# Overlapping the boundaries between the three matmul passes: per-bank completion, interleaved evacuation and transposes, earlier first loads, and peeled stationary and normalisation work

A Trainium2 kernel in raw Bass, reviewed for correctness before it was run.

## The reference

~~~python
import numpy as np
import jax
import jax.numpy as jnp
def _softmax(x, axis=-1):
    return jax.nn.softmax(x, axis=axis)
def _gelu(x):
    return jax.nn.gelu(x, approximate=True)
def _silu(x):
    return jax.nn.silu(x)
def _sigmoid(x):
    return jax.nn.sigmoid(x)
def _layernorm(x, axis=-1, eps=1e-05):
    m = jnp.mean(x, axis=axis, keepdims=True)
    v = jnp.var(x, axis=axis, keepdims=True)
    return (x - m) / jnp.sqrt(v + eps)
def _scatter_add(tgt, idx, src, axis=0):
    return tgt.at[idx].add(src)
def _segment_sum(src, seg, n):
    return jax.ops.segment_sum(src, seg, n)
kernel_name = 'mk_adj_resnorm_d2_adj_r2_0d8848'
def setup_inputs(seed: int=0):
    np.random.seed(seed)
    _w = jnp.asarray
    def _rec_inputs():
        import jax
        import jax.numpy as jnp
        _gk = jax.random.key(seed)
        x = -0.0005207 + 1.001 * jax.random.normal(jax.random.fold_in(_gk, 1), (4096, 128), jnp.float32)
        _a = jax.random.bernoulli(jax.random.fold_in(_gk, 2), 0.00195312, (4096, 4096))
        _a = jnp.logical_or(_a, jnp.swapaxes(_a, -1, -2))
        _a = jnp.logical_or(_a, jnp.eye(4096, dtype=bool))
        _af = _a.astype(jnp.float32)
        _af = _af * jax.random.uniform(jax.random.fold_in(_gk, 3), (4096, 4096), jnp.float32, 0.05, 5.41998)
        adj = _af
        return (x, adj)
    x, adj = _rec_inputs()
    def _L0_gnn_setup():
        import jax, jax.numpy as jnp
        import numpy as np
        N = 4096
        C = 128
        key = jax.random.key(seed)
        k1, k2, k3 = jax.random.split(key, 3)
        x = jax.random.normal(k1, (N, C), dtype=jnp.float32)
        evals = jax.random.uniform(k2, (N,), dtype=jnp.float32)
        evecs = jax.random.normal(k3, (N, N), dtype=jnp.float32)
        t = jnp.ones((1,), dtype=jnp.float32)
        return {'x': x, 'evals': evals, 'evecs': evecs, 't': t}
    _L0_gnn_all = _L0_gnn_setup()
    _L0_gnn_in = {k: v for k, v in _L0_gnn_all.items() if k in ('evals', 't')}
    del _L0_gnn_all
    def _L1_gnn_setup():
        import jax, jax.numpy as jnp
        import numpy as np
        N = 4096
        F_IN = 128
        F_OUT = 128
        key = jax.random.key(seed)
        k1, k2, k3, k4 = jax.random.split(key, 4)
        x = jax.random.normal(k1, (N, F_IN), dtype=jnp.float32)
        adj = jax.random.uniform(k2, (N, N), dtype=jnp.float32)
        bound = 1.0 / np.sqrt(F_IN)
        W = jax.random.uniform(k3, (F_OUT, F_IN), minval=-bound, maxval=bound, dtype=jnp.float32)
        b = jax.random.uniform(k4, (F_OUT,), minval=-bound, maxval=bound, dtype=jnp.float32)
        return {'x': x, 'adj': adj, 'W': W, 'b': b}
    _L1_gnn_all = _L1_gnn_setup()
    _L1_gnn_in = {k: v for k, v in _L1_gnn_all.items() if k in ('W', 'b')}
    del _L1_gnn_all
    return {'x': x, 'adj': adj, 'L0_gnn_evals': _L0_gnn_in['evals'], 'L0_gnn_t': _L0_gnn_in['t'], 'L1_gnn_W': _L1_gnn_in['W'], 'L1_gnn_b': _L1_gnn_in['b']}
def reference(x, adj, L0_gnn_evals, L0_gnn_t, L1_gnn_W, L1_gnn_b):
    import jax
    import jax.numpy as jnp
    def _L0_gnn_ref(x, evals, evecs, t):
        import jax, jax.numpy as jnp
        import numpy as np
        N = 4096
        C = 128
        t_eff = jnp.clip(t[0], 1e-08, None)
        x_spec = jnp.einsum('nk,nc->kc', evecs, x)
        coefs = jnp.exp(-evals * t_eff)[:, None]
        out = jnp.einsum('nk,kc->nc', evecs, coefs * x_spec)
        return out
    def _L1_gnn_ref(x, adj, W, b):
        import jax, jax.numpy as jnp
        import numpy as np
        N = 4096
        F_IN = 128
        F_OUT = 128
        rowsum = adj.sum(axis=1)
        d_inv_sqrt = jnp.power(rowsum, -0.5)
        d_inv_sqrt = jnp.where(jnp.isinf(d_inv_sqrt), 0.0, d_inv_sqrt)
        adj_norm = d_inv_sqrt[:, None] * adj * d_inv_sqrt[None, :]
        h = adj_norm @ x
        return h @ W.T + b
    x = _layernorm(x + _L0_gnn_ref(x, L0_gnn_evals, adj, L0_gnn_t), axis=-1)
    x = _layernorm(x + _L1_gnn_ref(x, adj, L1_gnn_W, L1_gnn_b), axis=-1)
    return x
_drawn_inputs = setup_inputs
def setup_inputs(seed=0):
    import zlib
    import numpy as np
    out = dict(_drawn_inputs(seed))
    spreads = {}
    factors = {}
    for name, (base, spread) in spreads.items():
        noise = np.random.default_rng([zlib.crc32(name.encode()), seed]).standard_normal(out[name].shape)
        drawn = base * np.exp(spread * noise) if base else spread * noise
        out[name] = jnp.asarray(drawn.astype(out[name].dtype))
    for name, factor in factors.items():
        out[name] = (out[name] * factor).astype(out[name].dtype)
    return out
~~~

## The kernel before

This version passed the check below.

~~~python
import concourse.bass as bass
from concourse import mybir
from contextlib import ExitStack
def spectral_gcn_kernel(
    nc: bass.Bass,
    x: bass.AP,
    adj: bass.AP,
    adj_t: bass.AP,
    evals: bass.AP,
    t: bass.AP,
    w_t: bass.AP,
    b: bass.AP,
    out: bass.AP,
):
    fp32 = mybir.dt.float32
    fp32r = mybir.dt.float32r
    ALU = mybir.AluOpType
    ACT = mybir.ActivationFunctionType
    P = nc.NUM_PARTITIONS
    N, C = x.shape
    TILES = N // P
    BANKS = 8
    BANK = N // BANKS
    GROUP = BANK // P
    GROUPS = TILES // GROUP
    RAW = GROUP
    HALVES = 2
    HALF = N // HALVES
    HALF_BANKS = BANKS // HALVES
    SPLIT = 4
    STAT = GROUP
    EVAC = 2
    EPS = 1e-5
    LAST = TILES * HALVES
    x_v = x.rearrange("(t p) c -> p t c", p=P)
    out_v = out.rearrange("(t p) c -> p t c", p=P)
    ctx = ExitStack()
    with ctx:
        def sb(name, shape, dt=fp32):
            return ctx.enter_context(nc.sbuf_tensor(name, shape, dt))
        def sem(name):
            return ctx.enter_context(nc.semaphore(name))
        raw = [sb(f"raw{s}", [P, N]) for s in range(RAW)]
        high = [sb(f"high{s}", [P, HALF], fp32r) for s in range(SPLIT)]
        low = [sb(f"low{s}", [P, HALF], fp32r) for s in range(SPLIT)]
        stat_high = [sb(f"stat_high{s}", [P, C], fp32r) for s in range(STAT)]
        stat_low = [sb(f"stat_low{s}", [P, C], fp32r) for s in range(STAT)]
        nodes = sb("nodes", [P, TILES, C])
        scaled = sb("scaled", [P, TILES, C])
        evac = [sb(f"evac{s}", [P, BANK]) for s in range(EVAC)]
        result = [sb(f"result{s}", [P, GROUP, C]) for s in range(2)]
        identity = sb("identity", [P, P])
        w_t_sb = sb("w_t_sb", [C, C])
        bias_row = sb("bias_row", [P, C])
        evals_sb = sb("evals_sb", [P, TILES])
        t_sb = sb("t_sb", [P, 1])
        t_eff = sb("t_eff", [P, 1])
        decay = sb("decay", [P, TILES])
        coefs = sb("coefs", [P, TILES])
        row_parts = sb("row_parts", [P, TILES, HALVES])
        row_sum = sb("row_sum", [P, TILES])
        row_zero = sb("row_zero", [P, TILES])
        row_safe = sb("row_safe", [P, TILES])
        row_keep = sb("row_keep", [P, TILES])
        row_pow = sb("row_pow", [P, TILES])
        d_inv = sb("d_inv", [P, TILES])
        minus_half = sb("minus_half", [P, TILES])
        stats = sb("stats", [P, 2, GROUP, 6])
        moments = sb("moments", [P, 2, GROUP, 2])
        var_eps = sb("var_eps", [P, 2, GROUP])
        rstd = sb("rstd", [P, 2, GROUP])
        psum = [ctx.enter_context(nc.psum_tensor(f"bank{k}", [P, BANK], fp32)) for k in range(BANKS)]
        x_loaded = sem("x_loaded")
        small_loaded = sem("small_loaded")
        weights_loaded = sem("weights_loaded")
        raw_loaded = [sem(f"raw_loaded{s}") for s in range(RAW)]
        high_ready = sem("high_ready")
        low_ready = sem("low_ready")
        stat_ready = sem("stat_ready")
        products_done = sem("products_done")
        constants_ready = sem("constants_ready")
        decay_step = sem("decay_step")
        coefs_ready = sem("coefs_ready")
        evacuated = sem("evacuated")
        turned = sem("turned")
        scaled_ready = sem("scaled_ready")
        bank_read = sem("bank_read")
        row_step = sem("row_step")
        row_pow_ready = sem("row_pow_ready")
        d_inv_ready = sem("d_inv_ready")
        norm_step = sem("norm_step")
        var_ready = sem("var_ready")
        rstd_ready = sem("rstd_ready")
        normed = sem("normed")
        bias_added = sem("bias_added")
        result_ready = sem("result_ready")
        stored = [sem(f"stored{s}") for s in range(2)]
        block = ctx.enter_context(nc.Block())
        def first_tile(pas):
            return RAW if pas == 1 else 0
        def raw_round(pas, g):
            return (g + 1, g + 1 + GROUPS, g + 2 * GROUPS)[pas]
        def turn_order(pas):
            return [(k + first_tile(pas + 1) // GROUP) % BANKS for k in range(BANKS)]
        @block.sync
        def _(sp):
            def load(source, pas, g, m, row):
                if not (pas == 0 and isinstance(g, int) and g == 0):
                    sp.wait_ge(low_ready, (g * GROUP + (pas * TILES + m - RAW + 1)) * HALVES)
                sp.dma_start(raw[m][:, :], source[bass.ds(row, P), :]).then_inc(raw_loaded[m], 16)
            for m in range(GROUP):
                load(adj, 0, 0, m, m * P)
            with sp.Fori(1, GROUPS) as g:
                for m in range(GROUP):
                    load(adj, 0, g, m, (g * GROUP + m) * P)
            with sp.Fori(0, GROUPS - 1) as g:
                for m in range(GROUP):
                    load(adj_t, 1, g, m, (g * GROUP + m + RAW) * P)
            for m in range(GROUP):
                load(adj_t, 1, GROUPS - 1, m, m * P)
            with sp.Fori(1, GROUPS) as g:
                for m in range(GROUP):
                    load(adj_t, 2, g, m, (g * GROUP + m) * P)
            for k in range(BANKS):
                sp.wait_ge(result_ready, k + 1)
                sp.dma_start(out_v[:, k * GROUP:(k + 1) * GROUP, :], result[k % 2][:, :, :])\
                    .then_inc(stored[k % 2], 16)
            for s in range(2):
                sp.wait_ge(stored[s], 16 * BANKS // 2)
        @block.scalar
        def _(act):
            act.dma_start(nodes[:, :, :], x_v).then_inc(x_loaded, 16)
            act.dma_start(evals_sb[:, :], evals).then_inc(small_loaded, 16)
            act.dma_start(t_sb[:, :], t.partition_broadcast(P)).then_inc(small_loaded, 16)
            act.dma_start(w_t_sb[:, :], w_t).then_inc(weights_loaded, 16)
            act.dma_start(bias_row[:, :], b.partition_broadcast(P)).then_inc(weights_loaded, 16)
            act.wait_ge(decay_step, 2)
            act.activation(coefs[:, :], decay[:, :], ACT.Exp).then_inc(coefs_ready, 1)
            def split_high(pas, g, m):
                act.wait_ge(raw_loaded[m], 16 * raw_round(pas, g))
                for h in range(HALVES):
                    u = (g * GROUP + (pas * TILES + m)) * HALVES + h
                    slot = (m * HALVES + h) % SPLIT
                    if not (pas == 0 and isinstance(g, int) and g == 0 and m * HALVES + h < SPLIT):
                        act.wait_ge(products_done, u - (SPLIT - 1))
                    piece = raw[m][:, h * HALF:(h + 1) * HALF]
                    if pas == 0:
                        act.activation(high[slot][:, :], piece, ACT.Copy,
                                       accum_out=row_parts[:, bass.ds(g * GROUP + m, 1), h])\
                            .then_inc(high_ready, 1)
                    else:
                        act.activation(high[slot][:, :], piece, ACT.Copy).then_inc(high_ready, 1)
            def evacuate(pas):
                for n, k in enumerate(turn_order(pas)):
                    c = pas * BANKS + n
                    if n == 0:
                        act.wait_ge(products_done, (pas + 1) * LAST)
                    if c >= EVAC:
                        act.wait_ge(turned, c - EVAC + 1)
                    act.activation(evac[c % EVAC][:, :], psum[k][:, :], ACT.Copy).then_inc(evacuated, 1)
            for m in range(GROUP):
                split_high(0, 0, m)
            with act.Fori(1, GROUPS) as g:
                for m in range(GROUP):
                    split_high(0, g, m)
            for pas in (1, 2):
                evacuate(pas - 1)
                with act.Fori(0, GROUPS) as g:
                    for m in range(GROUP):
                        split_high(pas, g, m)
            evacuate(2)
        @block.tensor
        def _(pe):
            def products(pas, g, m, start=False, stop=False):
                pe.wait_ge(stat_ready, g * GROUP + (pas * TILES + m + 1))
                for h in range(HALVES):
                    u = (g * GROUP + (pas * TILES + m)) * HALVES + h
                    slot = (m * HALVES + h) % SPLIT
                    banks = range(h * HALF_BANKS, (h + 1) * HALF_BANKS)
                    pe.wait_ge(high_ready, u + 1)
                    for k in banks:
                        cols = slice((k % HALF_BANKS) * BANK, (k % HALF_BANKS + 1) * BANK)
                        pe.matmul(psum[k][:, :], stat_low[m][:, :], high[slot][:, cols],
                                  start=start, stop=False)
                    for k in banks:
                        cols = slice((k % HALF_BANKS) * BANK, (k % HALF_BANKS + 1) * BANK)
                        pe.matmul(psum[k][:, :], stat_high[m][:, :], high[slot][:, cols],
                                  start=False, stop=False)
                    pe.wait_ge(low_ready, u + 1)
                    for k in banks:
                        cols = slice((k % HALF_BANKS) * BANK, (k % HALF_BANKS + 1) * BANK)
                        mm = pe.matmul(psum[k][:, :], stat_high[m][:, :], low[slot][:, cols],
                                       start=False, stop=stop)
                    mm.then_inc(products_done, 1)
            def turn(pas):
                for n, k in enumerate(turn_order(pas)):
                    c = pas * BANKS + n
                    pe.wait_ge(evacuated, c + 1)
                    for m in range(GROUP):
                        cols = slice(m * P, (m + 1) * P)
                        mm = pe.transpose(psum[k][:, cols], evac[c % EVAC][:, cols], identity[:, :])
                    mm.then_inc(turned, 1)
            pe.wait_ge(constants_ready, 3)
            for pas in range(3):
                if pas:
                    pe.wait_ge(bank_read, pas * BANKS)
                for m in range(GROUP):
                    products(pas, 0, m, start=(m == 0))
                with pe.Fori(1, GROUPS - 1) as g:
                    for m in range(GROUP):
                        products(pas, g, m)
                for m in range(GROUP):
                    products(pas, GROUPS - 1, m, stop=(m == GROUP - 1))
                if pas < 2:
                    turn(pas)
            pe.wait_ge(weights_loaded, 32)
            for k in range(BANKS):
                c = 2 * BANKS + k
                pe.wait_ge(evacuated, c + 1)
                for m in range(GROUP):
                    cols = slice(m * P, (m + 1) * P)
                    mm = pe.matmul(psum[k][:, cols], evac[c % EVAC][:, cols], w_t_sb[:, :],
                                   start=True, stop=True)
                mm.then_inc(turned, 1)
        @block.gpsimd
        def _(pool):
            pool.memset(minus_half[:, :], -0.5).then_inc(constants_ready, 1)
            pool.memset(identity[:, :], 0.0).then_inc(constants_ready, 1)
            pool.wait_ge(constants_ready, 2)
            pool.affine_select(out=identity[:, :], in_=identity[:, :], compare_op=ALU.not_equal, fill=1.0,
                               base=0, pattern=[[-1, P]], channel_multiplier=1)\
                .then_inc(constants_ready, 1)
            def split_stationary(pas, g, m):
                source = nodes if pas == 0 else scaled
                tile = g * GROUP + (m + first_tile(pas))
                q = g * GROUP + (pas * TILES + m)
                if isinstance(tile, int):
                    tile %= TILES
                pool.wait_ge(x_loaded, 16)
                if not (pas == 0 and isinstance(g, int) and g == 0):
                    pool.wait_ge(products_done, (q - (STAT - 1)) * HALVES)
                pool.tensor_copy(stat_high[m][:, :], source[:, bass.ds(tile, 1), :].rearrange("p a c -> p (a c)"))
                pool.drain()
                pool.tensor_tensor(stat_low[m][:, :], source[:, bass.ds(tile, 1), :].rearrange("p a c -> p (a c)"),
                                   stat_high[m][:, :].bitcast(fp32), ALU.subtract).then_inc(stat_ready, 1)
            def rstds(c):
                pool.wait_ge(var_ready, c + 1)
                pool.tensor_tensor(rstd[:, c % 2, :], var_eps[:, c % 2, :], minus_half[:, 0:GROUP], ALU.pow)\
                    .then_inc(rstd_ready, 1)
            pool.wait_ge(x_loaded, 16)
            for m in range(GROUP):
                split_stationary(0, 0, m)
            with pool.Fori(1, GROUPS) as g:
                for m in range(GROUP):
                    split_stationary(0, g, m)
            pool.wait_ge(row_step, 4)
            pool.tensor_tensor(row_pow[:, :], row_safe[:, :], minus_half[:, :], ALU.pow).then_inc(row_pow_ready, 1)
            with pool.Fori(0, GROUPS - 1) as g:
                pool.wait_ge(scaled_ready, g + 1)
                for m in range(GROUP):
                    split_stationary(1, g, m)
            pool.wait_ge(scaled_ready, BANKS)
            for m in range(GROUP):
                split_stationary(1, GROUPS - 1, m)
            for k in range(BANKS):
                rstds(k)
                pool.wait_ge(normed, k + 1)
                if k == 0:
                    pool.wait_ge(d_inv_ready, 1)
                tiles = slice(k * GROUP, (k + 1) * GROUP)
                pool.tensor_tensor(scaled[:, tiles, :], nodes[:, tiles, :],
                                   d_inv[:, tiles].unsqueeze(2).broadcast_to([P, GROUP, C]), ALU.mult)\
                    .then_inc(scaled_ready, 1)
            pool.wait_ge(scaled_ready, 2 * BANKS)
            with pool.Fori(0, GROUPS) as g:
                for m in range(GROUP):
                    split_stationary(2, g, m)
            pool.wait_ge(weights_loaded, 32)
            for tile in range(TILES):
                add = pool.tensor_tensor(nodes[:, tile, :], nodes[:, tile, :], bias_row[:, :], ALU.add)
            add.then_inc(bias_added, 1)
            for k in range(BANKS):
                rstds(BANKS + k)
        @block.vector
        def _(dve):
            dve.wait_ge(small_loaded, 32)
            dve.tensor_scalar(t_eff[:, :], t_sb[:, :], 1e-8, -1.0, ALU.max, ALU.mult).then_inc(decay_step, 1)
            dve.wait_ge(decay_step, 1)
            dve.tensor_scalar(decay[:, :], evals_sb[:, :], t_eff[:, 0:1], None, ALU.mult).then_inc(decay_step, 1)
            def split_low(pas, g, m):
                for h in range(HALVES):
                    u = (g * GROUP + (pas * TILES + m)) * HALVES + h
                    slot = (m * HALVES + h) % SPLIT
                    dve.wait_ge(high_ready, u + 1)
                    dve.tensor_tensor(low[slot][:, :], raw[m][:, h * HALF:(h + 1) * HALF],
                                      high[slot][:, :].bitcast(fp32), ALU.subtract).then_inc(low_ready, 1)
            steps = [0]
            def step_done(instruction):
                instruction.then_inc(norm_step, 1)
                steps[0] += 1
                dve.wait_ge(norm_step, steps[0])
            def normalise(c, rows, to):
                s = c % 2
                for m in range(GROUP):
                    last = dve.bn_stats(stats[:, s, m, :], rows[:, m, :])
                step_done(last)
                for m in range(GROUP):
                    last = dve.bn_aggr(moments[:, s, m, :], stats[:, s, m, :])
                step_done(last)
                dve.tensor_scalar(var_eps[:, s, :], moments[:, s, :, 1], EPS, None, ALU.add)\
                    .then_inc(var_ready, 1)
                dve.wait_ge(rstd_ready, c + 1)
                for m in range(GROUP):
                    last = dve.tensor_scalar(to[:, m, :], rows[:, m, :], moments[:, s, m, 0:1],
                                             rstd[:, s, m:m + 1], ALU.subtract, ALU.mult)
                return last
            def bank(k):
                return psum[k][:, :].rearrange("p (m c) -> p m c", m=GROUP)
            def spread(column, tiles):
                return column[:, tiles].unsqueeze(2).broadcast_to([P, GROUP, C])
            with dve.Fori(0, GROUPS) as g:
                for m in range(GROUP):
                    split_low(0, g, m)
            dve.wait_ge(coefs_ready, 1)
            for n, k in enumerate(turn_order(0)):
                tiles = slice(k * GROUP, (k + 1) * GROUP)
                dve.wait_ge(turned, n + 1)
                last = dve.tensor_tensor(scaled[:, tiles, :], bank(k), spread(coefs, tiles), ALU.mult)
                last.then_inc(scaled_ready, 1)
                dve.wait_ge(scaled_ready, n + 1)
                dve.sem_inc(bank_read, 1)
            dve.tensor_tensor(row_sum[:, :], row_parts[:, :, 0], row_parts[:, :, 1], ALU.add).then_inc(row_step, 1)
            dve.wait_ge(row_step, 1)
            dve.tensor_scalar(row_zero[:, :], row_sum[:, :], 0.0, None, ALU.is_equal).then_inc(row_step, 1)
            dve.tensor_scalar(row_keep[:, :], row_sum[:, :], 0.0, None, ALU.not_equal).then_inc(row_step, 1)
            dve.wait_ge(row_step, 3)
            dve.tensor_tensor(row_safe[:, :], row_sum[:, :], row_zero[:, :], ALU.add).then_inc(row_step, 1)
            with dve.Fori(0, GROUPS) as g:
                for m in range(GROUP):
                    split_low(1, g, m)
            dve.wait_ge(row_pow_ready, 1)
            dve.tensor_tensor(d_inv[:, :], row_pow[:, :], row_keep[:, :], ALU.mult).then_inc(d_inv_ready, 1)
            for k in turn_order(1):
                rows = nodes[:, k * GROUP:(k + 1) * GROUP, :]
                dve.wait_ge(turned, BANKS + k + 1)
                step_done(dve.tensor_tensor(rows, bank(k), rows, ALU.add))
                dve.sem_inc(bank_read, 1)
                normalise(k, rows, rows).then_inc(normed, 1)
            with dve.Fori(0, GROUPS) as g:
                for m in range(GROUP):
                    split_low(2, g, m)
            dve.wait_ge(bias_added, 1)
            for k in range(BANKS):
                tiles = slice(k * GROUP, (k + 1) * GROUP)
                rows = scaled[:, tiles, :]
                dve.wait_ge(turned, 2 * BANKS + k + 1)
                step_done(dve.tensor_tensor(rows, bank(k), spread(d_inv, tiles), ALU.mult))
                step_done(dve.tensor_tensor(rows, rows, nodes[:, tiles, :], ALU.add))
                if k >= 2:
                    dve.wait_ge(stored[k % 2], 16 * (k // 2))
                normalise(BANKS + k, rows, result[k % 2][:, :, :]).then_inc(result_ready, 1)
def kernel(**inputs):
    import numpy as _np
    import concourse.bacc as _bacc
    from concourse import mybir as _mybir
    from concourse.bass_utils import run_bass_kernel_spmd as _run
    x, adj = _np.asarray(inputs["x"]), _np.asarray(inputs["adj"])
    n, c = x.shape
    partitions = 128
    laid_out = {
        "x": x,
        "adj": adj,
        "adj_t": adj.T,
        "evals": _np.asarray(inputs["L0_gnn_evals"]).reshape(n // partitions, partitions).T,
        "t": _np.asarray(inputs["L0_gnn_t"]),
        "w_t": _np.asarray(inputs["L1_gnn_W"]).T,
        "b": _np.asarray(inputs["L1_gnn_b"]),
    }
    nc = _bacc.Bacc("TRN2", target_bir_lowering=False, num_devices=1)
    arrays, args = {}, []
    for name, a in laid_out.items():
        a = _np.ascontiguousarray(a)
        arrays[f"in_{name}_dram"] = a
        args.append(nc.dram_tensor(f"in_{name}_dram", a.shape, _mybir.dt.from_np(a.dtype), kind="ExternalInput").ap())
    args.append(nc.dram_tensor("out_0_dram", (n, c), _mybir.dt.float32, kind="ExternalOutput").ap())
    spectral_gcn_kernel(nc, *args)
    r = _run(nc, [arrays], core_ids=[0])
    return r.results[0]["out_0_dram"]
~~~

## The change

The change shortens the gaps before, between and after the three adjacency passes. The last tile of each pass is multiplied bank by bank, so that ScalarE can evacuate a finished bank and TensorE can turn it two banks later while the remaining banks still accumulate. The next pass's first splits, layer normalisations and row scalings are peeled out of their loops and interleaved with that work. The first x and adj transfers are cut smaller so that the first matmul starts sooner.

~~~diff
--- before.py
+++ after.py
@@ -28,9 +28,11 @@
     HALF = N // HALVES
     HALF_BANKS = BANKS // HALVES
     SPLIT = 4
     STAT = GROUP
-    EVAC = 2
+    EVAC = 3
+    TURN_LAG = 2
+    PEELED = BANKS // GROUP + 1
     EPS = 1e-5
     LAST = TILES * HALVES
     x_v = x.rearrange("(t p) c -> p t c", p=P)
     out_v = out.rearrange("(t p) c -> p t c", p=P)
@@ -70,8 +72,10 @@
         var_eps = sb("var_eps", [P, 2, GROUP])
         rstd = sb("rstd", [P, 2, GROUP])
         psum = [ctx.enter_context(nc.psum_tensor(f"bank{k}", [P, BANK], fp32)) for k in range(BANKS)]
         x_loaded = sem("x_loaded")
+        x_rest_loaded = sem("x_rest_loaded")
+        half_loaded = sem("half_loaded")
         small_loaded = sem("small_loaded")
         weights_loaded = sem("weights_loaded")
         raw_loaded = [sem(f"raw_loaded{s}") for s in range(RAW)]
         high_ready = sem("high_ready")
@@ -80,12 +84,13 @@
         products_done = sem("products_done")
         constants_ready = sem("constants_ready")
         decay_step = sem("decay_step")
         coefs_ready = sem("coefs_ready")
+        bank_done = sem("bank_done")
         evacuated = sem("evacuated")
         turned = sem("turned")
+        bank_read = sem("bank_read")
         scaled_ready = sem("scaled_ready")
-        bank_read = sem("bank_read")
         row_step = sem("row_step")
         row_pow_ready = sem("row_pow_ready")
         d_inv_ready = sem("d_inv_ready")
         norm_step = sem("norm_step")
@@ -100,16 +105,26 @@
             return RAW if pas == 1 else 0
         def raw_round(pas, g):
             return (g + 1, g + 1 + GROUPS, g + 2 * GROUPS)[pas]
         def turn_order(pas):
-            return [(k + first_tile(pas + 1) // GROUP) % BANKS for k in range(BANKS)]
+            first = first_tile(pas + 1) // GROUP
+            return [first] + [k for k in range(BANKS) if k != first]
+        def groups(engine, start, end, body):
+            with engine.Fori(start, end) as g:
+                for m in range(GROUP):
+                    body(g, m)
         @block.sync
         def _(sp):
             def load(source, pas, g, m, row):
                 if not (pas == 0 and isinstance(g, int) and g == 0):
                     sp.wait_ge(low_ready, (g * GROUP + (pas * TILES + m - RAW + 1)) * HALVES)
                 sp.dma_start(raw[m][:, :], source[bass.ds(row, P), :]).then_inc(raw_loaded[m], 16)
-            for m in range(GROUP):
+            sp.dma_start(nodes[:, 0:GROUP, :], x_v[:, 0:GROUP, :]).then_inc(x_loaded, 16)
+            sp.dma_start(raw[0][:, 0:HALF], adj[0:P, 0:HALF]).then_inc(half_loaded, 16)
+            sp.dma_start(raw[0][:, HALF:N], adj[0:P, HALF:N]).then_inc(raw_loaded[0], 16)
+            load(adj, 0, 0, 1, P)
+            sp.dma_start(nodes[:, GROUP:TILES, :], x_v[:, GROUP:TILES, :]).then_inc(x_rest_loaded, 16)
+            for m in range(2, GROUP):
                 load(adj, 0, 0, m, m * P)
             with sp.Fori(1, GROUPS) as g:
                 for m in range(GROUP):
                     load(adj, 0, g, m, (g * GROUP + m) * P)
@@ -128,21 +143,24 @@
             for s in range(2):
                 sp.wait_ge(stored[s], 16 * BANKS // 2)
         @block.scalar
         def _(act):
-            act.dma_start(nodes[:, :, :], x_v).then_inc(x_loaded, 16)
             act.dma_start(evals_sb[:, :], evals).then_inc(small_loaded, 16)
             act.dma_start(t_sb[:, :], t.partition_broadcast(P)).then_inc(small_loaded, 16)
             act.dma_start(w_t_sb[:, :], w_t).then_inc(weights_loaded, 16)
             act.dma_start(bias_row[:, :], b.partition_broadcast(P)).then_inc(weights_loaded, 16)
             act.wait_ge(decay_step, 2)
             act.activation(coefs[:, :], decay[:, :], ACT.Exp).then_inc(coefs_ready, 1)
             def split_high(pas, g, m):
-                act.wait_ge(raw_loaded[m], 16 * raw_round(pas, g))
+                very_first = pas == 0 and isinstance(g, int) and g == 0
                 for h in range(HALVES):
+                    if very_first and m == 0 and h == 0:
+                        act.wait_ge(half_loaded, 16)
+                    else:
+                        act.wait_ge(raw_loaded[m], 16 * raw_round(pas, g))
                     u = (g * GROUP + (pas * TILES + m)) * HALVES + h
                     slot = (m * HALVES + h) % SPLIT
-                    if not (pas == 0 and isinstance(g, int) and g == 0 and m * HALVES + h < SPLIT):
+                    if not (very_first and m * HALVES + h < SPLIT):
                         act.wait_ge(products_done, u - (SPLIT - 1))
                     piece = raw[m][:, h * HALF:(h + 1) * HALF]
                     if pas == 0:
                         act.activation(high[slot][:, :], piece, ACT.Copy,
@@ -152,77 +170,85 @@
                         act.activation(high[slot][:, :], piece, ACT.Copy).then_inc(high_ready, 1)
             def evacuate(pas):
                 for n, k in enumerate(turn_order(pas)):
                     c = pas * BANKS + n
-                    if n == 0:
-                        act.wait_ge(products_done, (pas + 1) * LAST)
+                    act.wait_ge(bank_done, c + 1)
                     if c >= EVAC:
                         act.wait_ge(turned, c - EVAC + 1)
                     act.activation(evac[c % EVAC][:, :], psum[k][:, :], ACT.Copy).then_inc(evacuated, 1)
             for m in range(GROUP):
                 split_high(0, 0, m)
-            with act.Fori(1, GROUPS) as g:
-                for m in range(GROUP):
-                    split_high(0, g, m)
+            groups(act, 1, GROUPS, lambda g, m: split_high(0, g, m))
             for pas in (1, 2):
+                split_high(pas, 0, 0)
                 evacuate(pas - 1)
-                with act.Fori(0, GROUPS) as g:
-                    for m in range(GROUP):
-                        split_high(pas, g, m)
+                for m in range(1, GROUP):
+                    split_high(pas, 0, m)
+                groups(act, 1, GROUPS, lambda g, m: split_high(pas, g, m))
             evacuate(2)
         @block.tensor
         def _(pe):
-            def products(pas, g, m, start=False, stop=False):
+            def product(k, stationary, part, start=False, stop=False):
+                cols = slice((k % HALF_BANKS) * BANK, (k % HALF_BANKS + 1) * BANK)
+                return pe.matmul(psum[k][:, :], stationary[:, :], part[:, cols], start=start, stop=stop)
+            def products(pas, g, m, first=False):
                 pe.wait_ge(stat_ready, g * GROUP + (pas * TILES + m + 1))
                 for h in range(HALVES):
                     u = (g * GROUP + (pas * TILES + m)) * HALVES + h
                     slot = (m * HALVES + h) % SPLIT
                     banks = range(h * HALF_BANKS, (h + 1) * HALF_BANKS)
+                    if first and pas:
+                        pe.wait_ge(bank_read, (pas - 1) * BANKS + (h + 1) * HALF_BANKS)
                     pe.wait_ge(high_ready, u + 1)
                     for k in banks:
-                        cols = slice((k % HALF_BANKS) * BANK, (k % HALF_BANKS + 1) * BANK)
-                        pe.matmul(psum[k][:, :], stat_low[m][:, :], high[slot][:, cols],
-                                  start=start, stop=False)
+                        product(k, stat_low[m], high[slot], start=first)
                     for k in banks:
-                        cols = slice((k % HALF_BANKS) * BANK, (k % HALF_BANKS + 1) * BANK)
-                        pe.matmul(psum[k][:, :], stat_high[m][:, :], high[slot][:, cols],
-                                  start=False, stop=False)
+                        product(k, stat_high[m], high[slot])
                     pe.wait_ge(low_ready, u + 1)
                     for k in banks:
-                        cols = slice((k % HALF_BANKS) * BANK, (k % HALF_BANKS + 1) * BANK)
-                        mm = pe.matmul(psum[k][:, :], stat_high[m][:, :], low[slot][:, cols],
-                                       start=False, stop=stop)
+                        mm = product(k, stat_high[m], low[slot])
                     mm.then_inc(products_done, 1)
-            def turn(pas):
+            def turn(pas, n):
+                k, c = turn_order(pas)[n], pas * BANKS + n
+                pe.wait_ge(evacuated, c + 1)
+                for m in range(GROUP):
+                    cols = slice(m * P, (m + 1) * P)
+                    if pas < 2:
+                        mm = pe.transpose(psum[k][:, cols], evac[c % EVAC][:, cols], identity[:, :])
+                    else:
+                        mm = pe.matmul(psum[k][:, cols], evac[c % EVAC][:, cols], w_t_sb[:, :],
+                                       start=True, stop=True)
+                mm.then_inc(turned, 1)
+            def last_products(pas):
+                m = GROUP - 1
+                pe.wait_ge(stat_ready, (pas + 1) * TILES)
                 for n, k in enumerate(turn_order(pas)):
-                    c = pas * BANKS + n
-                    pe.wait_ge(evacuated, c + 1)
-                    for m in range(GROUP):
-                        cols = slice(m * P, (m + 1) * P)
-                        mm = pe.transpose(psum[k][:, cols], evac[c % EVAC][:, cols], identity[:, :])
-                    mm.then_inc(turned, 1)
+                    h = n // HALF_BANKS
+                    slot = (m * HALVES + h) % SPLIT
+                    u = (pas + 1) * LAST - HALVES + h
+                    if n % HALF_BANKS == 0:
+                        pe.wait_ge(high_ready, u + 1)
+                    product(k, stat_low[m], high[slot])
+                    product(k, stat_high[m], high[slot])
+                    if n % HALF_BANKS == 0:
+                        pe.wait_ge(low_ready, u + 1)
+                    product(k, stat_high[m], low[slot], stop=True).then_inc(bank_done, 1)
+                    if n % HALF_BANKS == HALF_BANKS - 1:
+                        pe.sem_inc(products_done, 1)
+                    if n >= TURN_LAG:
+                        turn(pas, n - TURN_LAG)
+                for n in range(BANKS - TURN_LAG, BANKS):
+                    turn(pas, n)
             pe.wait_ge(constants_ready, 3)
             for pas in range(3):
-                if pas:
-                    pe.wait_ge(bank_read, pas * BANKS)
-                for m in range(GROUP):
-                    products(pas, 0, m, start=(m == 0))
-                with pe.Fori(1, GROUPS - 1) as g:
-                    for m in range(GROUP):
-                        products(pas, g, m)
-                for m in range(GROUP):
-                    products(pas, GROUPS - 1, m, stop=(m == GROUP - 1))
-                if pas < 2:
-                    turn(pas)
-            pe.wait_ge(weights_loaded, 32)
-            for k in range(BANKS):
-                c = 2 * BANKS + k
-                pe.wait_ge(evacuated, c + 1)
-                for m in range(GROUP):
-                    cols = slice(m * P, (m + 1) * P)
-                    mm = pe.matmul(psum[k][:, cols], evac[c % EVAC][:, cols], w_t_sb[:, :],
-                                   start=True, stop=True)
-                mm.then_inc(turned, 1)
+                if pas == 2:
+                    pe.wait_ge(weights_loaded, 32)
+                for m in range(GROUP):
+                    products(pas, 0, m, first=(m == 0))
+                groups(pe, 1, GROUPS - 1, lambda g, m: products(pas, g, m))
+                for m in range(GROUP - 1):
+                    products(pas, GROUPS - 1, m)
+                last_products(pas)
         @block.gpsimd
         def _(pool):
             pool.memset(minus_half[:, :], -0.5).then_inc(constants_ready, 1)
             pool.memset(identity[:, :], 0.0).then_inc(constants_ready, 1)
@@ -235,72 +261,82 @@
                 tile = g * GROUP + (m + first_tile(pas))
                 q = g * GROUP + (pas * TILES + m)
                 if isinstance(tile, int):
                     tile %= TILES
+                rows = source[:, bass.ds(tile, 1), :].rearrange("p a c -> p (a c)")
                 pool.wait_ge(x_loaded, 16)
                 if not (pas == 0 and isinstance(g, int) and g == 0):
                     pool.wait_ge(products_done, (q - (STAT - 1)) * HALVES)
-                pool.tensor_copy(stat_high[m][:, :], source[:, bass.ds(tile, 1), :].rearrange("p a c -> p (a c)"))
+                pool.tensor_copy(stat_high[m][:, :], rows)
                 pool.drain()
-                pool.tensor_tensor(stat_low[m][:, :], source[:, bass.ds(tile, 1), :].rearrange("p a c -> p (a c)"),
-                                   stat_high[m][:, :].bitcast(fp32), ALU.subtract).then_inc(stat_ready, 1)
+                pool.tensor_tensor(stat_low[m][:, :], rows, stat_high[m][:, :].bitcast(fp32), ALU.subtract)\
+                    .then_inc(stat_ready, 1)
             def rstds(c):
                 pool.wait_ge(var_ready, c + 1)
                 pool.tensor_tensor(rstd[:, c % 2, :], var_eps[:, c % 2, :], minus_half[:, 0:GROUP], ALU.pow)\
                     .then_inc(rstd_ready, 1)
-            pool.wait_ge(x_loaded, 16)
-            for m in range(GROUP):
-                split_stationary(0, 0, m)
-            with pool.Fori(1, GROUPS) as g:
-                for m in range(GROUP):
-                    split_stationary(0, g, m)
-            pool.wait_ge(row_step, 4)
-            pool.tensor_tensor(row_pow[:, :], row_safe[:, :], minus_half[:, :], ALU.pow).then_inc(row_pow_ready, 1)
-            with pool.Fori(0, GROUPS - 1) as g:
-                pool.wait_ge(scaled_ready, g + 1)
-                for m in range(GROUP):
-                    split_stationary(1, g, m)
-            pool.wait_ge(scaled_ready, BANKS)
-            for m in range(GROUP):
-                split_stationary(1, GROUPS - 1, m)
-            for k in range(BANKS):
-                rstds(k)
+            def scale_rows(k):
+                tiles = slice(k * GROUP, (k + 1) * GROUP)
                 pool.wait_ge(normed, k + 1)
-                if k == 0:
-                    pool.wait_ge(d_inv_ready, 1)
-                tiles = slice(k * GROUP, (k + 1) * GROUP)
                 pool.tensor_tensor(scaled[:, tiles, :], nodes[:, tiles, :],
                                    d_inv[:, tiles].unsqueeze(2).broadcast_to([P, GROUP, C]), ALU.mult)\
                     .then_inc(scaled_ready, 1)
-            pool.wait_ge(scaled_ready, 2 * BANKS)
-            with pool.Fori(0, GROUPS) as g:
-                for m in range(GROUP):
-                    split_stationary(2, g, m)
+                pool.wait_ge(scaled_ready, k + 1)
+            pool.wait_ge(x_loaded, 16)
+            for m in range(GROUP):
+                split_stationary(0, 0, m)
+            pool.wait_ge(x_rest_loaded, 16)
+            groups(pool, 1, GROUPS, lambda g, m: split_stationary(0, g, m))
+            pool.wait_ge(bank_read, 1)
+            for m in range(GROUP):
+                split_stationary(1, 0, m)
+            pool.wait_ge(row_step, 4)
+            pool.tensor_tensor(row_pow[:, :], row_safe[:, :], minus_half[:, :], ALU.pow).then_inc(row_pow_ready, 1)
+            pool.wait_ge(bank_read, BANKS)
+            groups(pool, 1, GROUPS - 1, lambda g, m: split_stationary(1, g, m))
+            for m in range(GROUP):
+                split_stationary(1, GROUPS - 1, m)
+            pool.wait_ge(d_inv_ready, 1)
+            rstds(0)
+            scale_rows(0)
+            for m in range(GROUP):
+                split_stationary(2, 0, m)
+            for k in range(1, BANKS):
+                rstds(k)
+                scale_rows(k)
+                tile = k + GROUP - 1
+                split_stationary(2, tile // GROUP, tile % GROUP)
+            for tile in range(BANKS + GROUP - 1, PEELED * GROUP):
+                split_stationary(2, tile // GROUP, tile % GROUP)
             pool.wait_ge(weights_loaded, 32)
-            for tile in range(TILES):
-                add = pool.tensor_tensor(nodes[:, tile, :], nodes[:, tile, :], bias_row[:, :], ALU.add)
-            add.then_inc(bias_added, 1)
+            for k in range(BANKS):
+                rows = nodes[:, k * GROUP:(k + 1) * GROUP, :]
+                pool.tensor_tensor(rows, rows, bias_row[:, :].unsqueeze(1).broadcast_to([P, GROUP, C]), ALU.add)\
+                    .then_inc(bias_added, 1)
+            groups(pool, PEELED, GROUPS, lambda g, m: split_stationary(2, g, m))
             for k in range(BANKS):
                 rstds(BANKS + k)
         @block.vector
         def _(dve):
             dve.wait_ge(small_loaded, 32)
             dve.tensor_scalar(t_eff[:, :], t_sb[:, :], 1e-8, -1.0, ALU.max, ALU.mult).then_inc(decay_step, 1)
             dve.wait_ge(decay_step, 1)
             dve.tensor_scalar(decay[:, :], evals_sb[:, :], t_eff[:, 0:1], None, ALU.mult).then_inc(decay_step, 1)
-            def split_low(pas, g, m):
+            def split_low(pas, g, m, h):
+                u = (g * GROUP + (pas * TILES + m)) * HALVES + h
+                slot = (m * HALVES + h) % SPLIT
+                dve.wait_ge(high_ready, u + 1)
+                dve.tensor_tensor(low[slot][:, :], raw[m][:, h * HALF:(h + 1) * HALF],
+                                  high[slot][:, :].bitcast(fp32), ALU.subtract).then_inc(low_ready, 1)
+            def split_tile(pas, g, m):
                 for h in range(HALVES):
-                    u = (g * GROUP + (pas * TILES + m)) * HALVES + h
-                    slot = (m * HALVES + h) % SPLIT
-                    dve.wait_ge(high_ready, u + 1)
-                    dve.tensor_tensor(low[slot][:, :], raw[m][:, h * HALF:(h + 1) * HALF],
-                                      high[slot][:, :].bitcast(fp32), ALU.subtract).then_inc(low_ready, 1)
+                    split_low(pas, g, m, h)
             steps = [0]
             def step_done(instruction):
                 instruction.then_inc(norm_step, 1)
                 steps[0] += 1
                 dve.wait_ge(norm_step, steps[0])
-            def normalise(c, rows, to):
+            def row_stats(c, rows):
                 s = c % 2
                 for m in range(GROUP):
                     last = dve.bn_stats(stats[:, s, m, :], rows[:, m, :])
                 step_done(last)
@@ -308,58 +344,82 @@
                     last = dve.bn_aggr(moments[:, s, m, :], stats[:, s, m, :])
                 step_done(last)
                 dve.tensor_scalar(var_eps[:, s, :], moments[:, s, :, 1], EPS, None, ALU.add)\
                     .then_inc(var_ready, 1)
+            def normalise(c, rows, to):
+                s = c % 2
                 dve.wait_ge(rstd_ready, c + 1)
                 for m in range(GROUP):
                     last = dve.tensor_scalar(to[:, m, :], rows[:, m, :], moments[:, s, m, 0:1],
                                              rstd[:, s, m:m + 1], ALU.subtract, ALU.mult)
                 return last
             def bank(k):
                 return psum[k][:, :].rearrange("p (m c) -> p m c", m=GROUP)
-            def spread(column, tiles):
-                return column[:, tiles].unsqueeze(2).broadcast_to([P, GROUP, C])
-            with dve.Fori(0, GROUPS) as g:
-                for m in range(GROUP):
-                    split_low(0, g, m)
+            def bank_tiles(k):
+                return slice(k * GROUP, (k + 1) * GROUP)
+            groups(dve, 0, GROUPS, lambda g, m: split_tile(0, g, m))
+            split_tile(1, 0, 0)
             dve.wait_ge(coefs_ready, 1)
             for n, k in enumerate(turn_order(0)):
-                tiles = slice(k * GROUP, (k + 1) * GROUP)
+                tiles = bank_tiles(k)
                 dve.wait_ge(turned, n + 1)
-                last = dve.tensor_tensor(scaled[:, tiles, :], bank(k), spread(coefs, tiles), ALU.mult)
-                last.then_inc(scaled_ready, 1)
-                dve.wait_ge(scaled_ready, n + 1)
-                dve.sem_inc(bank_read, 1)
+                dve.tensor_tensor(scaled[:, tiles, :], bank(k),
+                                  coefs[:, tiles].unsqueeze(2).broadcast_to([P, GROUP, C]), ALU.mult)\
+                    .then_inc(bank_read, 1)
+            for m in range(1, GROUP):
+                split_tile(1, 0, m)
             dve.tensor_tensor(row_sum[:, :], row_parts[:, :, 0], row_parts[:, :, 1], ALU.add).then_inc(row_step, 1)
             dve.wait_ge(row_step, 1)
             dve.tensor_scalar(row_zero[:, :], row_sum[:, :], 0.0, None, ALU.is_equal).then_inc(row_step, 1)
             dve.tensor_scalar(row_keep[:, :], row_sum[:, :], 0.0, None, ALU.not_equal).then_inc(row_step, 1)
             dve.wait_ge(row_step, 3)
             dve.tensor_tensor(row_safe[:, :], row_sum[:, :], row_zero[:, :], ALU.add).then_inc(row_step, 1)
-            with dve.Fori(0, GROUPS) as g:
-                for m in range(GROUP):
-                    split_low(1, g, m)
+            groups(dve, 1, GROUPS, lambda g, m: split_tile(1, g, m))
             dve.wait_ge(row_pow_ready, 1)
             dve.tensor_tensor(d_inv[:, :], row_pow[:, :], row_keep[:, :], ALU.mult).then_inc(d_inv_ready, 1)
-            for k in turn_order(1):
-                rows = nodes[:, k * GROUP:(k + 1) * GROUP, :]
+            split_tile(2, 0, 0)
+            def add_bank(k):
+                rows = nodes[:, bank_tiles(k), :]
                 dve.wait_ge(turned, BANKS + k + 1)
-                step_done(dve.tensor_tensor(rows, bank(k), rows, ALU.add))
-                dve.sem_inc(bank_read, 1)
-                normalise(k, rows, rows).then_inc(normed, 1)
-            with dve.Fori(0, GROUPS) as g:
-                for m in range(GROUP):
-                    split_low(2, g, m)
-            dve.wait_ge(bias_added, 1)
-            for k in range(BANKS):
-                tiles = slice(k * GROUP, (k + 1) * GROUP)
-                rows = scaled[:, tiles, :]
+                dve.tensor_tensor(rows, bank(k), rows, ALU.add).then_inc(bank_read, 1)
+            add_bank(0)
+            dve.wait_ge(bank_read, BANKS + 1)
+            row_stats(0, nodes[:, bank_tiles(0), :])
+            for k in range(1, BANKS):
+                add_bank(k)
+                if k == 2:
+                    normalise(0, nodes[:, bank_tiles(0), :], nodes[:, bank_tiles(0), :]).then_inc(normed, 1)
+            dve.wait_ge(bank_read, 2 * BANKS)
+            for tile in range(1, PEELED * GROUP):
+                split_low(2, tile // GROUP, tile % GROUP, 0)
+                if tile < BANKS:
+                    row_stats(tile, nodes[:, bank_tiles(tile), :])
+                split_low(2, tile // GROUP, tile % GROUP, 1)
+                if tile < BANKS:
+                    rows = nodes[:, bank_tiles(tile), :]
+                    normalise(tile, rows, rows).then_inc(normed, 1)
+            groups(dve, PEELED, GROUPS, lambda g, m: split_tile(2, g, m))
+            def last_sums(k):
+                rows = scaled[:, bank_tiles(k), :]
                 dve.wait_ge(turned, 2 * BANKS + k + 1)
-                step_done(dve.tensor_tensor(rows, bank(k), spread(d_inv, tiles), ALU.mult))
-                step_done(dve.tensor_tensor(rows, rows, nodes[:, tiles, :], ALU.add))
+                for m in range(GROUP):
+                    tile = k * GROUP + m
+                    last = dve.scalar_tensor_tensor(out=rows[:, m, :], in0=bank(k)[:, m, :],
+                                                    scalar=d_inv[:, tile:tile + 1], in1=nodes[:, tile, :],
+                                                    op0=ALU.mult, op1=ALU.add)
+                step_done(last)
+                row_stats(BANKS + k, rows)
+            def last_rows(k):
                 if k >= 2:
                     dve.wait_ge(stored[k % 2], 16 * (k // 2))
-                normalise(BANKS + k, rows, result[k % 2][:, :, :]).then_inc(result_ready, 1)
+                normalise(BANKS + k, scaled[:, bank_tiles(k), :], result[k % 2][:, :, :])\
+                    .then_inc(result_ready, 1)
+            dve.wait_ge(bias_added, BANKS)
+            for k in range(BANKS):
+                last_sums(k)
+                if k:
+                    last_rows(k - 1)
+            last_rows(BANKS - 1)
 def kernel(**inputs):
     import numpy as _np
     import concourse.bacc as _bacc
     from concourse import mybir as _mybir
~~~

## The check

The check is the build for the chip, then a run in the instruction-level simulator with its race detector on. The run must end, and the outputs must be finite and agree with the reference within bounds. The ways it can end:

A. it passes
B. a data race: two accesses to the same memory (SBUF, PSUM or DRAM) that nothing orders, a PSUM bank conflict among them
C. a semaphore race: a wait that different increments can meet, or an increment or clear that is not ordered with a wait and can change what the wait sees
D. deadlock or hang: instructions wait on each other for ever, whether the build finds the cycle, the simulator stops, or the run times out
E. NaN or inf turns up in an output or on the way
F. wrong values: finite, but they differ from the reference by more than the check allows
G. a read of memory that was never written or still holds another tile's data, or an access out of bounds
H. the build refuses the kernel: no space, an operand or instruction that the hardware rules do not allow, or a check of the builder such as low-precision accumulation
I. the chip stops the program with an error

## The review, before the run

**Counts.** Each pass gives `products_done` 31 × 2 matmul increments plus two from `pe.sem_inc(products_done, 1)`, so 64. `bank_done`, `evacuated` and `turned` each gain 8 per pass. `bank_read` gains 8 in each of passes 0 and 1. `normed`, `scaled_ready` and `bias_added` reach 8, `var_ready` and `rstd_ready` reach 16. All waits match.

**Startup loads.** `raw[0]` arrives in halves. ScalarE waits `half_loaded` for the first and `raw_loaded[0]` for the second, so the rounds are unchanged. Pool waits `x_rest_loaded` before tiles 4 to 31. Safe.

**Bank order.** `turn_order(0)` is [1,0,2,…,7], so n = 0..3 stays in half 0 and `h = n // HALF_BANKS` is right. The first group of pass 1 reads tiles 4–7, which are bank 1, after `bank_read` ≥ 1. The next pass's `start=True` matmuls wait `bank_read` for 4 and then 8 banks of the right half. PSUM is ordered.

**evac.** There are three slots. The write for c waits `turned` ≥ c−2, so turn c−3 is finished. TensorE lags two banks, so there is no cycle.

**high and low.** Splits u = 64 and 65 wait 61 and 62, which are matmul increments. Slots 2 and 3 are refilled only after `evacuate`, which waits all eight `bank_done`. VectorE inherits that order through `high_ready`. Safe.

**Pass 2 interleave.** VectorE at tile t needs product t−2. Pool at k = t has needed `products_done` through tile t−2. Product t−2 needs only work already issued, so there is no deadlock. `scaled` is waited through `scaled_ready` before `split_stationary(2, …)` reads it, and tile k+3 lies within the scaled banks.

**Statistics buffers.** Parity reuse of `rstd` and `var_eps` is guarded by `rstd_ready` and `var_ready`. `last_sums(k)` runs one bank ahead of `last_rows(k-1)`, which two slots allow. The `scalar_tensor_tensor` has one PSUM tensor input.

**Space and numerics.** `evac` adds 2 KiB per partition, for roughly 176 KiB in all. The products are the same, in another order.

**Least trusted: `pe.sem_inc(products_done, 1)` in `last_products`.** Earlier increments rode on the matmul: `mm.then_inc(products_done, 1)`. Here the final matmul carries `bank_done`, and a separate semaphore instruction raises `products_done`. The Trainium skill's PSUM page says that a sequencer instruction waits only for earlier instructions to be dispatched, so such an increment is not a completion signal. The old kernel respected this on VectorE, with `dve.wait_ge(scaled_ready, n + 1)` before `dve.sem_inc(bank_read, 1)`. No wait on `bank_done` precedes the new one.

One consumer relies on it. For `split_stationary(1, 0, 3)`, q = 35, so Pool waits `products_done` ≥ (35−3)·2 = 64, exactly the second `sem_inc`. It then overwrites `stat_high[3]` and `stat_low[3]`, the stationaries of `last_products`.

Pool's other guard, `bank_read` ≥ 1, proves only that turn 0 finished, and that turn was issued after product n = 2. When TensorE's sequencer reaches the `sem_inc` at n = 7, its latest wait is `evacuated` ≥ 5, from `turn(pas, 4)`. That proves products through n = 4. The matmuls for n = 5, 6 and 7 may still be queued or reading `stat_high[3]`.

`split_stationary(2, 0, 3)` repeats this at 128. Its `normed` ≥ 1 guard covers turns 0 to 2, again products only through n = 4.

A wait on `bank_done` ≥ (pas+1)·8 before the second `sem_inc`, or in Pool, would close it. A semaphore race is less likely: the `sem_inc` to 63 follows `evacuated` ≥ 1 of that pass, hence the completed increment to 62. The pass outcome depends on the detector treating `sem_inc` as ordered after in-flight matmuls.

Chances: A 0.31, B 0.57, C 0.04, D 0.02, E 0.01, F 0.02, G 0.01, H 0.02, I 0.00.

Forecast: B

## The result

The version failed with a data race.

~~~text
RaceCondition: Single-core race (core 0)
WRITE(stat_high3) without proper synchronization with prior op READ(stat_high3) which is PE instruction #788, but this WRITE is only synchronized with PE instructions through #767.
Prior Instruction I-1081 :  PE Matmult out=[dt.float32@bank7_set:[[512, 128], [1, 512]]] in=[dt.float32r@low3_set+1536:[[2048, 128], [1, 512]], dt.float32r@stat_high3_set:[[128, 128], [1, 128]]] start_tensor_calc=False stop_tensor_calc=True tile_size=(128, 128) tile_position=(0, 0)  update:S[bank_done]++1
Current Instruction I-2086 :  PL TensorCopy wait:S[products_done]>=64 out=[dt.float32r@stat_high3_set:[[128, 128], [1, 128]]] in=[dt.float32@scaled_set+896:[[4096, 128], [1, 128]]] 
~~~

## The repair

A later version passed the same check. Against the failing version:

~~~diff
--- before.py
+++ after.py
@@ -171,7 +171,11 @@
             def evacuate(pas):
                 for n, k in enumerate(turn_order(pas)):
                     c = pas * BANKS + n
-                    act.wait_ge(bank_done, c + 1)
+                    h, behind = divmod(n, HALF_BANKS)
+                    if behind == HALF_BANKS - 1:
+                        act.wait_ge(products_done, (pas + 1) * LAST - HALVES + h + 1)
+                    else:
+                        act.wait_ge(bank_done, (pas * HALVES + h) * (HALF_BANKS - 1) + behind + 1)
                     if c >= EVAC:
                         act.wait_ge(turned, c - EVAC + 1)
                     act.activation(evac[c % EVAC][:, :], psum[k][:, :], ACT.Copy).then_inc(evacuated, 1)
@@ -231,9 +235,8 @@
                     product(k, stat_high[m], high[slot])
                     if n % HALF_BANKS == 0:
                         pe.wait_ge(low_ready, u + 1)
-                    product(k, stat_high[m], low[slot], stop=True).then_inc(bank_done, 1)
-                    if n % HALF_BANKS == HALF_BANKS - 1:
-                        pe.sem_inc(products_done, 1)
+                    mm = product(k, stat_high[m], low[slot], stop=True)
+                    mm.then_inc(products_done if n % HALF_BANKS == HALF_BANKS - 1 else bank_done, 1)
                     if n >= TURN_LAG:
                         turn(pas, n - TURN_LAG)
                 for n in range(BANKS - TURN_LAG, BANKS):
~~~

## Which parts matter

Each of these was run through the same check:

- only the part of the repair at lines 234 to 236 (from `product(k, stat_high[m], low[slot], stop=True).then_inc(bank_done, 1)`) of the failing version: deadlocked ("DeadlockException: Deadlock detected! / simulate(): machine quiescent with 34 timeline(s) still parked — deadlock: /   core 0 I-1087: parked on DeviceAcquire { device: Engine { engine: PE, component: WAIT_STAGE }, role: OTHER, parts: DeviceParts { mask: 65535, mode: 0 } }")

## Why

**The fault.** The last tile of each pass is multiplied bank by bank in `last_products`. There the final matmul of each bank carries `bank_done`. At the end of each half, `products_done` is raised by a separate instruction, `pe.sem_inc(products_done, 1)`. Before the change that increment rode on the matmul itself: `mm.then_inc(products_done, 1)`. The separate increment says only that TensorE's sequencer has reached it, not that the matmuls before it have finished.

**The access named by the tool.** The read is the matmul into `bank7_set` with `low3_set+1536` and `stat_high3_set`.
- With m = 3 and h = 1 the slot is (3·2+1) % 4 = 3.
- Bank 7 uses columns from (7 % 4)·512 = 1536.
- This is the last product of n = 7.

The write takes its source from `scaled_set+896`. Since 896 / 128 = 7, it is tile 7, which in pass 1 is g = 0, m = 3.

In `split_stationary` that call has q = 32 + 3 = 35, so it waits `products_done` ≥ (35−3)·2 = 64. The first 62 increments ride on matmuls, and 63 and 64 are the two `sem_inc`s of pass 0. The calls with m = 0, 1 and 2 wait for 58, 60 and 62, so m = 3 is the first to rest on a `sem_inc`.

**Why "only through #767".** When TensorE reaches the second `sem_inc`, its latest wait is `evacuated` ≥ 5, in `turn(pas, 4)`. ScalarE gives that only after `bank_done` ≥ 5, so products through n = 4 are proved finished.

Counting back from #788, with only matmuls and transposes counted:
- three products for n = 7;
- four transposes and three products for n = 6;
- four transposes and three products for n = 5;
- four transposes.

That is 21, and #767 is then the last product of n = 4. The numbering rule is an inference, but the fit is exact. Pool's `pool.wait_ge(bank_read, 1)` covers only turn 0 and adds nothing.

**The repair.** The lines that cure the race are those in `last_products`. The fourth bank's final matmul of each half now carries `products_done`, and the other three carry `bank_done`. A count of 64 then means that matmul has completed, and matmuls complete in program order. The ordering is real, so this does not merely silence the check.

The ScalarE lines have no part in the race, but they are needed. `bank_done` now rises by 6 per pass instead of 8, so the old `act.wait_ge(bank_done, c + 1)` no longer fits.

The run of the TensorE part alone shows this: it deadlocked. By reading:
- In pass 0 `bank_done` ends at 6.
- ScalarE at c = 6 waits for 7, ahead of the activation that raises `evacuated` to 7.
- TensorE, after its last product, stands in `turn(0, 6)` at `evacuated` ≥ 7.
- The next `bank_done` increment is in pass 1's `last_products`, later in TensorE's code.

Each waits for the other. The tool names a parked PE instruction. Which one it is, is not shown.

**Not settled.** The ScalarE part alone was not run; by reading it leaves the `sem_inc` in place. A Pool wait on `bank_done` ≥ (pas+1)·8 would also order the write (not run). The same gap at the next boundary, q = 67 waiting for 128, follows by reading; the one report printed does not cover it. Whether a matmul may carry two increments is not shown.

## On a chip

It could do harm on a chip: the Trainium skill's PSUM page says an increment on a sequencer-only instruction can fire while earlier engine work is still in flight, so Pool could replace `stat_high[3]` and `stat_low[3]` before the last matmuls of a pass have used them, giving wrong sums. How often the timing would allow this rests on nothing shown.

## The review in hindsight

The review forecast B and named the cause. The deciding step was to ask what `pe.sem_inc(products_done, 1)` proves, and then to find a consumer that needs exactly that count: "Pool waits `products_done` ≥ (35−3)·2 = 64, exactly the second `sem_inc`". The tool reported that wait, that buffer and the write from tile 7.

It then closed the other ways in which the order might hold. It found that `bank_read` ≥ 1 covers only turn 0, and that `evacuated` ≥ 5 "proves products through n = 4". That limit agrees with the tool's #767 if only matmuls and transposes are numbered.

Checking that `high` and `low` had another guard, through `evacuate` and `high_ready`, kept the doubt on the stationary buffers. Its proposed extra wait on `bank_done` differs from the repair and was not run.

## What to carry to other kernels

When a change moves a semaphore increment off an engine instruction onto a separate `sem_inc`, treat that increment as saying "issued", and search for every wait whose count needs it. Work out which earlier waits on the same engine happen to prove completion, and how far. When the repair puts the increment back on the instruction in place of another, recount every wait on the semaphore that lost it; the run of half the repair deadlocked for want of that.
